# A change to a kernel

A Trainium2 kernel in raw Bass. Each change is traced through the code before it is run; then its result is given, and at the end why.

## The inputs

From the reference program:

~~~python
kernel_name = 'mk_vit_tower_cls_d1_tok_img768_r4_f83ebf'
~~~

The reference program's inputs, by name, type and shape:

~~~text
x: float32 [16, 3, 128, 128]
cls_tok: float32 [1, 1, 192]
L0_tok_W: float32 [192, 768]
L0_tok_b: float32 [192]
L0_attn_qkv_w: float32 [192, 576]
L0_attn_qkv_b: float32 [576]
L0_attn_proj_w: float32 [192, 192]
L0_attn_proj_b: float32 [192]
L0_ffn_Wg: float32 [192, 8]
L0_ffn_bg: float32 [8]
L0_ffn_W1: float32 [8, 192, 768]
L0_ffn_b1: float32 [8, 768]
L0_ffn_W2: float32 [8, 768, 192]
L0_ffn_b2: float32 [8, 192]
~~~

## The kernel

This version passes the check below. Parts that the changes do not touch are left out, as marked.

~~~python
import concourse.bass as bass
from concourse import mybir
from contextlib import ExitStack
F32 = mybir.dt.float32
U32 = mybir.dt.uint32
I32 = mybir.dt.int32
BF16 = mybir.dt.bfloat16
ALU = mybir.AluOpType
ACT = mybir.ActivationFunctionType
AX = mybir.AxisListType
B = 16
C_IN, IMG, PATCH = 3, 128, 16
NPATCH = (IMG // PATCH) ** 2
N = NPATCH + 1
D = 192
DH_, DL_ = 128, D - 128
KT = PATCH * PATCH * C_IN // 128
H, DH = 12, 16
HH = H // 2
CH = HH * DH
VA = DH + 1
XW = N + VA
PAIRS = B // 2
ITERS = 6
E, HID = 8, 768
MT = HID // 128
TILES = PAIRS + 1
NTOK = B * N
ROWS = 128
TOPK = 2
SLOTS = 128
ST = (TOPK * NTOK + E * (SLOTS - 1)) // SLOTS
G = TOPK * TILES
# ... lines 34 to 36 left out
EPS = 1e-5
# ... lines 38 to 40 left out
class Area:
    def __init__(self, tensor):
        self.tensor, self.used = tensor, 0
    def take(self, n):
        self.used += n
        return self.tensor[:, self.used - n:self.used]
    def again(self):
        self.used = 0
def build(nc, xp, cls_tok, tok_w, tok_b, qkv_w, qk_b, v_b, proj_w, proj_b, wg, bg, w1, b1, w2, b2, out):
    ctx = ExitStack()
    with ctx:
        def sb(name, shape, dt=F32):
            return ctx.enter_context(nc.sbuf_tensor(name, shape, dt))
        def sem(name):
            return ctx.enter_context(nc.semaphore(name))
        tokw = sb("tokw", [128, KT, D])
        tokb = sb("tokb", [128, D])
# ... lines 58 to 65 left out
        wg_h = sb("wg_h", [DH_, E])
        wg_l = sb("wg_l", [DL_, E])
        bgb = sb("bgb", [128, E])
        ident = sb("ident", [128, 128])
        ones = sb("ones", [1, N])
        mask = sb("mask", [CH, HH])
        hid = sb("hid", [128, TILES, D])
# ... lines 73 to 80 stand in the diff
        xT_l = sb("xT_l", [DL_, 2, N])
        qT = [front.take(4 * N).rearrange("p (f m n) -> p f m n", f=2, m=2) for s in range(2)]
        kT = [front.take(4 * N)[0:CH].rearrange("p (f m n) -> p f m n", f=2, m=2) for s in range(2)]
        spare = sb("spare", [128, 4 * HH * N])
        kbd = [t.rearrange("p (f m h n) -> p f m h n", f=2, m=2, h=HH) for t in (front.take(4 * HH * N), spare[:, :])]
# ... lines 86 to 91 left out
        wall = sb("wall", [ROWS, B * H, VA])
        csum = sb("csum", [N, B * H])
        mx2 = sb("mx2", [N, 2])
        grow = sb("grow", [1, 4])
# ... lines 96 to 101 stand in the diff
        V = [spare[0:N, HH * N * c:HH * N * (c + 1)].rearrange("p (h n) -> p h n", n=N) for c in range(4)]
        Fin = [area.take(HH * N).rearrange("p (h n) -> p h n", n=N) for c in range(4)]
        den = sb("den", [N, 2, H])
        rden = sb("rden", [N, 2, H])
        ctxv = sb("ctxv", [N, 2, D])
        cT_h = sb("cT_h", [DH_, 2, NPATCH])
# ... lines 108 to 119 stand in the diff
        ysum = area.take(D)
        yout = [area.take(D) for p in range(2)]
# ... lines 122 to 129 stand in the diff
        topf = sb("topf", [128, TILES, TOPK])
        gk = sb("gk", [128, 4, TILES])
        chosen = sb("chosen", [128, TOPK, TILES, E])
# ... lines 133 to 167 left out
        token_of = sb("token_of", [128, 2, TOPK, TILES], BF16)
        npad_row = sb("npad_row", [128, 1])
        tri_e = sb("tri_e", [128, E, E])
        before = sb("before", [128, 128])
        before_b = sb("before_b", [128, 128], BF16)
        ones_b = sb("ones_b", [128, 128], BF16)
        w1h = big[:, 0:E * HID].rearrange("p (e n) -> p e n", e=E)
        w1l = big[0:DL_ + 1, E * HID:2 * E * HID].rearrange("p (e n) -> p e n", e=E)
        w2a = sb("w2a", [128, E, MT * D])
        x2_rows = nc.dram_tensor("x2_rows", (NTOK, D), F32).ap()
        sums = nc.dram_tensor("sums", (NTOK + SLOTS, D), F32).ap()
        sx = [ctx.enter_context(nc.psum_tensor(f"sx{m}", [128, 2, 512], F32)) for m in range(2)]
        bank = [ctx.enter_context(nc.psum_tensor(f"bank{b}", [128, 512], F32)) for b in range(4)]
        half_heads = [sx[m][0:N, :, 0:HH * N].rearrange("p b (h n) -> p b h n", n=N) for m in range(2)]
        gram = [sx[m][0:N, :, 0:HH * XW].rearrange("p b (h n) -> p b h n", n=XW) for m in range(2)]
        HP, HTP = sx
        XP, YP = bank[0], bank[1:3]
        P = [sx[c // 2][0:N, c % 2, 0:HH * N] for c in range(4)]
# ... lines 186 to 196 stand in the diff
            sem(n) for n in ("emb_done", "emb_free", "stat_ok", "mv_ok"))
        eps_ok, sqrt_ok, rstd_ok = (sem(n) for n in ("eps_ok", "sqrt_ok", "rstd_ok"))
        xncls_ok, clsT_done, clsT_ok, xn_ok, xnT_done, xT_ok = (
            sem(n) for n in ("xncls_ok", "clsT_done", "clsT_ok", "xn_ok", "xnT_done", "xT_ok"))
        qk_done, v_done, q_ok, k_ok, kbd_ok, vx_ok = (
            sem(n) for n in ("qk_done", "v_done", "q_ok", "k_ok", "kbd_ok", "vx_ok"))
# ... lines 203 to 209 left out
        t_ok, p1_done, qs_ok, sm_ok, v_ok, p2_done, fin_ok = (
            sems(n, 4) for n in ("t_ok", "p1_done", "qs_ok", "sm_ok", "v_ok", "p2_done", "fin_ok"))
        hb_ok, wv_done, den_ok, rden_ok, ctx_ok, ctxT_done, cT_ok, proj_done, h2_ok, stat2_ok, mv2_ok = (
            sem(n) for n in ("hb_ok", "wv_done", "den_ok", "rden_ok", "ctx_ok", "ctxT_done", "cT_ok", "proj_done",
                             "h2_ok", "stat2_ok", "mv2_ok"))
        eps2_ok, sqrt2_ok, rstd2_ok, x2_ok, x2T_done, x2T_ok = (
            sem(n) for n in ("eps2_ok", "sqrt2_ok", "rstd2_ok", "x2_ok", "x2T_done", "x2T_ok"))
        logit_done, logit_ok, top_ok, topi_ok, topf_ok, gdiff_ok, gexp_ok = (
            sem(n) for n in ("logit_done", "logit_ok", "top_ok", "topi_ok", "topf_ok", "gdiff_ok", "gexp_ok"))
        token_ok, inp_idx_ok, b2_in, ysum_ok, gsplit_ok, found_ok = (
            sem(n) for n in ("token_ok", "inp_idx_ok", "b2_in", "ysum_ok", "gsplit_ok", "found_ok"))
        chosen_ok, count_ok, total_done, rank_done = (
            sem(n) for n in ("chosen_ok", "count_ok", "total_done",
                             "rank_done"))
        sge_ok, in_j_ok, slot_p_ok, in_p_ok, val_ok = (
# ... lines 225 to 232 stand in the diff
            sem(n) for n in ("xe_done", "xe_ok", "l1_done", "h_ok", "hT_done", "hT_ok", "l2_done", "y_ok"))
        block = ctx.enter_context(nc.Block())
# ... lines 235 to 240 stand in the diff
            return [(dram[(2 * t + m) * N + 1:(2 * t + m + 1) * N, :], slice(m * NPATCH, (m + 1) * NPATCH))
                    for m in range(2)]
# ... lines 243 to 272 stand in the diff
        @block.gpsimd
        def _(pool):
            pool.memset(ident[:, :], 0.0).then_inc(ident_zero, 1)
            pool.memset(mask[:, :], 1.0).then_inc(mask_one, 1)
            pool.memset(tri_e[:, :, :], 1.0).then_inc(tri_ok, 1)
            pool.memset(before[:, :], 1.0).then_inc(before_ok, 1)
# ... lines 279 to 281 left out
            for m in range(2):
                pool.wait_ge(eidx_ok, 5 + m)
                pool.iota(i_img[m * NPATCH:(m + 1) * NPATCH, 0:PAIRS], pattern=[[2, PAIRS]], base=m,
                          channel_multiplier=0).then_inc(eidx_ok, 1)
            pool.wait_ge(eidx_ok, 7)
            pool.iota(i_img[:, PAIRS:TILES], pattern=[[0, 1]], base=0, channel_multiplier=1).then_inc(eidx_ok, 1)
            for m in range(2):
                pool.wait_ge(eidx_ok, 8 + m)
                pool.iota(i_tok[m * NPATCH:(m + 1) * NPATCH], pattern=[[0, 1]], base=1,
# ... lines 291 to 298 stand in the diff
            pool.wait_ge(mask_one, 1)
            pool.affine_select(out=mask[:, :], in_=mask[:, :], compare_op=ALU.is_ge, fill=0.0, base=0,
                               pattern=[[-DH, HH]], channel_multiplier=1).then_inc(mask_half, 1)
# ... lines 302 to 306 left out
                               pattern=[[1, E], [-1, E]], channel_multiplier=0).then_inc(tri_ok, 1)
            pool.wait_ge(before_ok, 1)
            pool.affine_select(out=before[:, :], in_=before[:, :], compare_op=ALU.is_ge, fill=0.0, base=-1,
# ... lines 310 to 315 stand in the diff
                    pool.tensor_tensor(
                        kbd[s][0:CH, f], kT[s][:, f].unsqueeze(2).broadcast_to([CH, 2, HH, N]),
                        mask[:, :].unsqueeze(1).unsqueeze(3).broadcast_to([CH, 2, HH, N]), ALU.mult,
# ... lines 319 to 335 left out
            def gather(j):
                if j >= XINS:
                    pool.wait_ge(xe_done, j - XINS + 1)
                pool.indirect_dma_start(out=xin[j % XINS], out_offset=None, in_=x2_rows,
# ... lines 340 to 349 stand in the diff
                    pool.wait_ge(add_out, 16 * j)
                pool.indirect_dma_start(out=sums, out_offset=bass.IndirectOffsetOnAxis(ap=idx_add[:, j:j + 1], axis=0),
                                        in_=yout[j % 2], in_offset=None, compute_op=ALU.add).then_inc(add_out, 16)
# ... lines 353 to 355 left out
        def _(act):
            for dst, src in ((tokb[:, :], tok_b.partition_broadcast(128)),
                             (wqkv_h[:, :], qkv_w[0:DH_, :]), (wqkv_l[:, :], qkv_w[DH_:D, :]),
                             (qkb[:, :], qk_b), (vb[:, :], v_b.partition_broadcast(128)),
                             (wp_h[:, :], proj_w[0:DH_, :]), (wp_l[:, :], proj_w[DH_:D, :]),
                             (pb[:, :], proj_b.partition_broadcast(128)),
                             (wg_h[:, :], wg[0:DH_, :]), (wg_l[:, :], wg[DH_:D, :]),
# ... lines 363 to 370 stand in the diff
            act.wait_ge(clsT_done, 1)
            for k, (dst, rows) in enumerate(((xT_h, DH_), (xT_l, DL_))):
                act.copy(dst[:, :, NPATCH], bank[0][0:rows, k * 16:k * 16 + 2]).then_inc(clsT_ok, 1)
# ... lines 374 to 405 left out
            def attention(i, s, first, more):
                if more:
                    transposed_x(i + 1)
                if not first:
                    transpose_out(i - 1, 1)
                exponential(i, 0)
                if more:
                    qk_out(i + 1, 1 - s)
                if not first:
                    gram_out(i - 1, 1)
                transpose_out(i, 0)
                gram_out(i, 0)
# ... lines 418 to 423 stand in the diff
                attention(2 * ii + 2, 0, False, True)
            attention(PAIRS - 1, 1, False, False)
            transpose_out(PAIRS - 1, 1)
            gram_out(PAIRS - 1, 1)
            def square_out(g):
                for c in range(4):
                    act.wait_ge(p1_done[c], g + 1)
                    act.mul(Qs[c][0:N, :, :].rearrange("p h n -> p (h n)"), P[c], BETA).then_inc(qs_ok[c], 1)
            def context_out(j):
                act.wait_ge(ctxT_done, j + 1)
                for k, (dst, dstc, rows) in enumerate(((cT_h, cTc_h, DH_), (cT_l, cTc_l, DL_))):
                    settled(act)
# ... lines 436 to 456 stand in the diff
                act.wait_ge(xe_done, j + 1)
                if not isinstance(j, int) or j:
                    act.wait_ge(l1_done, j)
                act.copy(xe_h, XP[:, 0:SLOTS]).then_inc(xe_ok, 1)
                act.copy(xe_l[0:DL_], XP[0:DL_, SLOTS:2 * SLOTS]).then_inc(xe_ok, 1)
# ... lines 462 to 473 left out
            hidden_out(ST - 1)
        @block.vector
        def _(dve):
            dve.memset(ones[:, :], 1.0).then_inc(ones_ok, 1)
            dve.memset(mv[:, :, :], 1.0).then_inc(mv_init, 1)
# ... lines 479 to 508 stand in the diff
                    rows = 128 if t < PAIRS else B
                    dve.bn_aggr(dst[0:rows, t, :], stats[0:rows, t, :]).then_inc(mv_sem, 1)
                dve.wait_ge(mv_sem, TILES)
            with dve.Fori(0, PAIRS // 2) as it:
# ... lines 513 to 526 left out
            dve.tensor_scalar(xncls[:, :], hid[0:B, PAIRS, :], mv[0:B, PAIRS, 0:1], rstd[0:B, PAIRS:TILES],
                              ALU.subtract, ALU.mult).then_inc(xncls_ok, 1)
            def normalise(i):
                if not isinstance(i, int) or i:
                    dve.wait_ge(xnT_done, i)
                dve.tensor_scalar(xn[:, :], hid[:, i, :], mv[:, i, 0:1], rstd[:, i:i + 1] if isinstance(i, int) else
# ... lines 533 to 538 stand in the diff
                                  AX.X, ALU.max).then_inc(rmax_ok, 1)
                dve.wait_ge(rmax_ok, 2 * i + m + 1)
# ... lines 541 to 552 left out
            def column_sums(i, m):
                dve.wait_ge(xtv_ok, 2 * i + m + 1)
                settled(dve)
                dve.tensor_reduce(csum[:, bass.ds((2 * i + m) * H, H)], xtv[m][0:N, :, 0:N],
                                  AX.X, ALU.add).then_inc(csum_ok, 1)
            def attention(i, first, norm):
                maximum(i, 0)
                values(i, 0)
                if not first:
# ... lines 562 to 571 stand in the diff
            attention(PAIRS - 2, False, False)
            attention(PAIRS - 1, False, False)
            column_sums(PAIRS - 1, 1)
            dve.wait_ge(csum_ok, B)
# ... lines 576 to 593 left out
            def start(j, c):
                dve.tensor_scalar(T[c][0:N, :, :], gall[:, bass.ds((4 * j + c) * HH, HH), :], cscale[:, 0:1], None,
                                  ALU.mult).then_inc(t_ok[c], 1)
            def middle(g, c):
                dve.wait_ge(qs_ok[c], g + 1)
                dve.scalar_tensor_tensor(Sm[c][0:N, :, :].rearrange("p h n -> p (h n)"),
                                         T[c][0:N, :, :].rearrange("p h n -> p (h n)"), 28.0 * KAPPA, P[c],
                                         ALU.mult, ALU.add).then_inc(sm_ok[c], 1)
            def close(g, c, dst, done):
                dve.wait_ge(p2_done[c], g + 1)
                dve.wait_ge(v_ok[c], g + 1)
                dve.scalar_tensor_tensor(dst[c][0:N, :, :].rearrange("p h n -> p (h n)"),
                                         V[c][:, :, :].rearrange("p h n -> p (h n)"), CV, P[c],
                                         ALU.mult, ALU.add).then_inc(done[c], 1)
            def context(j):
                dve.wait_ge(wv_done, j + 1)
                prod = bank[0][0:N, 0:2 * H * VA].rearrange("p (g v) -> p g v", v=VA)
                dve.tensor_scalar(den[:, :, :].rearrange("p m h -> p (m h)"), prod[:, :, VA - 1],
                                  -0.25 / KAPPA, 1e-8, ALU.mult, ALU.max).then_inc(den_ok, 1)
                dve.wait_ge(den_ok, j + 1)
                dve.reciprocal(rden[:, :, :], den[:, :, :]).then_inc(rden_ok, 1)
                dve.wait_ge(rden_ok, j + 1)
                dve.scalar_tensor_tensor(
# ... lines 617 to 653 stand in the diff
            with dve.Fori(1, PAIRS - 1) as j:
# ... lines 655 to 683 stand in the diff
            dve.tensor_copy(topf[:, :, :], topi[:, :, 0:TOPK]).then_inc(topf_ok, 1)
            dve.wait_ge(topf_ok, 1)
            dve.wait_ge(gexp_ok, 1)
            dve.tensor_scalar(gk[:, 0, :], gk[:, 1, :], 1.0, None, ALU.add).then_inc(gate_step, 1)
# ... lines 688 to 802 left out
        def _(pe):
            def two(dst, st_h, st_l, mv_h, mv_l):
# ... lines 805 to 818 stand in the diff
            pe.transpose(bank[0][:, 0:B], xncls[:, 0:DH_], ident[0:B, 0:B])
            pe.transpose(bank[0][0:DL_, B:2 * B], xncls[:, DH_:D], ident[0:B, 0:B]).then_inc(clsT_done, 1)
            pe.wait_ge(clsT_ok, 2)
            def transpose_x(i):
                pe.wait_ge(xn_ok, i + 1)
                if not isinstance(i, int) or i:
                    pe.wait_ge(xT_ok, 2 * i)
                    pe.wait_ge(k_ok, 2 * i)
                pe.transpose(bank[0][:, 0:128], xn[:, 0:DH_], ident[:, :])
                pe.transpose(bank[0][0:DL_, 128:256], xn[:, DH_:D], ident[:, :]).then_inc(xnT_done, 1)
# ... lines 829 to 843 left out
            def scores(i, s, m):
# ... lines 845 to 850 left out
                for f in range(2):
                    last = pe.matmul(sx[m][0:N, f, 0:HH * N], qT[s][:, f, m, :],
                                     kbd[s][:, f, m, :, :].rearrange("p h n -> p (h n)"), start=True, stop=True)
                last.then_inc(score_done, 1)
            def transposes(i, m):
                pe.wait_ge(exp_ok, 2 * i + m + 1)
                for h in range(H):
                    last = pe.transpose(sx[m][0:N, h // HH, N * (h % HH):N * (h % HH) + N], xexp[m][:, h, :],
                                        ident[0:N, 0:N])
                last.then_inc(xt_done, 1)
            def products(i, m):
                pe.wait_ge(xtv_ok, 2 * i + m + 1)
                pe.wait_ge(vx_ok, 2 * i + m + 1)
                for h in range(H):
# ... lines 865 to 874 stand in the diff
                    project_qk(i + 1)
                if not first:
                    products(i - 1, 1)
                transposes(i, 0)
                if more:
                    project_v(i + 1, 0)
                scores(i, s, 1)
# ... lines 882 to 897 stand in the diff
            pe.wait_ge(ones_ok, 1)
            for a in range(2):
                last = pe.transpose(bank[2][0:1, a * N:a * N + N], mx2[:, a:a + 1], ident[0:N, 0:N])
            last.then_inc(gmaxT_done, 1)
            pe.wait_ge(gscale_ok, 1)
            pe.matmul(bank[2][0:N, 256:257], ones[:, :], grow2[0:1, 1:2], start=True, stop=True).then_inc(gbc_done, 1)
            def square(g, c):
                pe.wait_ge(t_ok[c], g + 1)
                for h in range(HH):
                    last = pe.matmul(P[c][:, N * h:N * h + N], T[c][:, h, :], T[c][:, h, :], start=True, stop=True)
                last.then_inc(p1_done[c], 1)
            def product(g, c):
                pe.wait_ge(qs_ok[c], g + 1)
                pe.wait_ge(sm_ok[c], g + 1)
                for h in range(HH):
                    last = pe.matmul(P[c][:, N * h:N * h + N], Qs[c][:, h, :], Sm[c][:, h, :], start=True, stop=True)
                last.then_inc(p2_done[c], 1)
            def apply(j):
                for c in range(4):
                    pe.wait_ge(fin_ok[c], j + 1)
                    for h in range(HH):
                        n = HH * c + h
                        last = pe.matmul(bank[0][0:N, VA * n:VA * n + VA], Fin[c][:, h, :],
                                         wall[:, bass.ds(2 * H * j + n, 1), :].rearrange("p a v -> p (a v)"),
                                         start=True, stop=True)
                last.then_inc(wv_done, 1)
            def transpose_context(j):
                pe.wait_ge(ctx_ok, j + 1)
                for m in range(2):
                    pe.transpose(bank[1][:, N * m:N * m + N], ctxv[:, m, 0:DH_], ident[0:N, 0:N])
                    last = pe.transpose(bank[1][0:DL_, 130 + N * m:130 + N * m + N], ctxv[:, m, DH_:D],
                                        ident[0:N, 0:N])
                last.then_inc(ctxT_done, 1)
            def project_context(j):
# ... lines 932 to 982 stand in the diff
            rank = bank[1][:, 0:G * E].rearrange("p (g e) -> p g e", e=E)
            pe.matmul(rank, before_b[:, :], chosen_b[:, :, :], start=True, stop=False)
            for g in range(G - 1):
                last = pe.matmul(rank[:, g + 1:G, :], ones_b[:, :],
# ... lines 987 to 989 left out
            def by_slot(dst, values):
                for g in range(G):
                    rows = 128 if g % TILES < PAIRS else B
                    last = pe.matmul(dst, in_p[0:rows, g, :], values[0:rows, g, :], start=(g == 0), stop=(g == G - 1))
# ... lines 994 to 1085 left out
~~~

## The check

Each version is built for the chip and then run in the instruction-level simulator with its race detector on. The run must end, and the outputs must be finite and agree with the reference within bounds. A version can fail by a data race, a semaphore race, a deadlock, NaN or inf, wrong values, a read of memory that it has not written, or a refusal by the build. The simulator fills memory that was never written with NaN and refuses most reads of bytes that still belong to an earlier tile.

## Change 1, to the kernel above

~~~diff
--- before.py
+++ after.py
@@ -73,8 +73,7 @@
         mv = sb("mv", [128, TILES, 2])
         rstd = sb("rstd", [128, TILES])
         stat = sb("stat", [128, TILES, 6])
-        front = Area(sb("front", [128, 2 * (KT * 128 + 2 * H * N + H * XW) + 4 * HH * N + 16 * N]))
-        patch = [front.take(KT * 128).rearrange("p (k n) -> p k n", k=KT) for s in range(2)]
+        front = Area(sb("front", [128, 2 * (2 * H * N + H * XW) + 4 * HH * N + 16 * N]))
         xn = sb("xn", [128, D])
         xncls = sb("xncls", [B, D])
         xT_h = sb("xT_h", [DH_, 2, N])
@@ -96,6 +95,8 @@
         grow2 = sb("grow2", [1, 2])
         cscale = sb("cscale", [N, 1])
         area = Area(sb("area", [ROWS, 16 * HH * N]))
+        patch = [area.take(KT * 128).rearrange("p (k n) -> p k n", k=KT) for t in range(PAIRS)]
+        area.again()
         T = [area.take(HH * N).rearrange("p (h n) -> p h n", n=N) for c in range(4)]
         Qs = [area.take(HH * N).rearrange("p (h n) -> p h n", n=N) for c in range(4)]
         Sm = [area.take(HH * N).rearrange("p (h n) -> p h n", n=N) for c in range(4)]
@@ -108,12 +109,12 @@
         cT_l = sb("cT_l", [DL_, 2, NPATCH])
         cTc_h = sb("cTc_h", [DH_, B])
         cTc_l = sb("cTc_l", [DL_, B])
-        mv2 = sb("mv2", [128, TILES, 2])
-        rstd2 = sb("rstd2", [128, TILES])
-        stat2 = sb("stat2", [128, TILES, 6])
+        stat2 = sb("stat2", [128, 2, 6])
+        mv2 = sb("mv2", [128, 2, 2])
+        std2 = sb("std2", [128, 2])
+        rstd2 = sb("rstd2", [128, 2])
         area.again()
         front.again()
-        x2 = area.take(TILES * D).rearrange("p (t d) -> p t d", d=D)
         hs = area.take(HID)
         hT = area.take(HID).rearrange("p (m n) -> p m n", m=MT)
         xin = [area.take(D) for p in range(XINS)]
@@ -122,8 +123,9 @@
         xe_h = area.take(SLOTS)
         xe_l = area.take(SLOTS)[0:DL_ + 1]
         b2t = front.take(E * D).rearrange("p (e d) -> p e d", e=E)
-        x2T_h = front.take(NTOK)
-        x2T_l = front.take(NTOK)[0:DL_]
+        x2 = [front.take(D) for k in range(2)]
+        x2T_h = front.take(128)
+        x2T_l = front.take(128)[0:DL_]
         logit = sb("logit", [128, TILES, E])
         top = sb("top", [128, TILES, 8])
         topi = sb("topi", [128, TILES, 8], U32)
@@ -186,11 +188,11 @@
         def sems(prefix, n):
             return [sem(f"{prefix}{k}") for k in range(n)]
         w_in, consts_in = sem("w_in"), sem("consts_in")
-        patch_in, cls_in = sems("patch_in", 2), sem("cls_in")
+        patch_in, cls_in = sems("patch_in", PAIRS), sem("cls_in")
         ident_zero, ident_ok, mask_one, mask_half, mask_ok, eidx_ok, tri_ok, before_ok = (
             sem(n) for n in ("ident_zero", "ident_ok", "mask_one", "mask_half", "mask_ok", "eidx_ok", "tri_ok",
                              "before_ok"))
-        zero_ok, tiles_zero = sem("zero_ok"), sem("tiles_zero")
+        zero_ok, rows_zero, tiles_zero = sem("zero_ok"), sem("rows_zero"), sem("tiles_zero")
         ones_ok, mv_init, qbs_ok, logit_zero = (
             sem(n) for n in ("ones_ok", "mv_init", "qbs_ok", "logit_zero"))
         emb_done, emb_free, stat_ok, mv_ok = (
@@ -225,8 +227,8 @@
             sem(n) for n in ("sge_ok", "in_j_ok", "slot_p_ok", "in_p_ok", "val_ok"))
         inv_done, pad_ok, idx_ok, gslot_ok, tcmp_ok, texp_ok, texpi_ok, xones_ok = (
             sem(n) for n in ("inv_done", "pad_ok", "idx_ok", "gslot_ok", "tcmp_ok", "texp_ok", "texpi_ok", "xones_ok"))
-        w2_in, w1_in, x2_out, sums_init, add_out, out_done = (
-            sem(n) for n in ("w2_in", "w1_in", "x2_out", "sums_init", "add_out", "out_done"))
+        w2_in, w1_in, rows_out, add_out, out_done = (
+            sem(n) for n in ("w2_in", "w1_in", "rows_out", "add_out", "out_done"))
         get_in = sems("get_in", XINS)
         scale_step, place_step, gate_step = (sem(n) for n in ("scale_step", "place_step", "gate_step"))
         xe_done, xe_ok, l1_done, h_ok, hT_done, hT_ok, l2_done, y_ok = (
@@ -235,6 +237,8 @@
         CONSTS = 11 * 16
         def settled(eng):
             eng.wait_ge(consts_in, CONSTS)
+        def rows_before(t):
+            return 16 + 64 * t
         def by_row(dram, t):
             if t == PAIRS:
                 return [(dram[0:NTOK, :].rearrange("(i n) d -> i n d", n=N)[:, 0, :], slice(0, B))]
@@ -243,30 +247,34 @@
         @block.sync
         def _(sp):
             sp.dma_start(tokw[:, :, :], tok_w).then_inc(w_in, 16)
-            sp.dma_start(patch[0][:, :, :], xp[0]).then_inc(patch_in[0], 16)
-            sp.dma_start(patch[1][:, :, :], xp[1]).then_inc(patch_in[1], 16)
+            for t in range(PAIRS):
+                sp.dma_start(patch[t][:, :, :], xp[t]).then_inc(patch_in[t], 16)
             sp.dma_start(hid[0:B, PAIRS, :], cls_tok[0, 0:1, :].partition_broadcast(B)).then_inc(cls_in, 16)
-            with sp.Fori(1, PAIRS // 2) as it:
-                for p in range(2):
-                    sp.wait_ge(emb_done, 2 * it + p - 1)
-                    sp.dma_start(patch[p][:, :, :], xp[2 * it + p]).then_inc(patch_in[p], 16)
+            sp.wait_ge(emb_done, PAIRS)
             sp.dma_start(w2a[:, :, :], w2).then_inc(w2_in, 16)
+            sp.wait_ge(consts_in, CONSTS)
+            sp.dma_start(sums[NTOK:NTOK + SLOTS, :], tokb[:, :]).then_inc(rows_out, 16)
             for c in range(4):
-                sp.wait_ge(t_ok[c], ITERS * (PAIRS - 1) + 1)
-            sp.dma_start(w1h, w1[:, 0:DH_, :].rearrange("e p n -> p e n")).then_inc(w1_in, 16)
-            sp.dma_start(w1l[0:DL_], w1[:, DH_:D, :].rearrange("e p n -> p e n")).then_inc(w1_in, 16)
-            sp.dma_start(w1l[DL_:DL_ + 1], b1.rearrange("e n -> (e n)").unsqueeze(0).rearrange(
-                "a (e n) -> a e n", e=E)).then_inc(w1_in, 16)
+                sp.wait_ge(t_ok[c], 1)
             sp.dma_start(b2t, b2.rearrange("e d -> (e d)").partition_broadcast(128).rearrange(
                 "p (e d) -> p e d", e=E)).then_inc(b2_in, 16)
-            for t in range(TILES):
+            def token_rows(t):
                 sp.wait_ge(x2_ok, t + 1)
                 for rows, part in by_row(x2_rows, t):
-                    sp.dma_start(rows, x2[part, t, :]).then_inc(x2_out, 16)
-            for t in range(TILES):
+                    sp.dma_start(rows, x2[t // PAIRS][part, :]).then_inc(rows_out, 16)
                 for rows, part in by_row(sums, t):
-                    sp.dma_start(rows, hid[part, t, :]).then_inc(sums_init, 16)
-            sp.dma_start(sums[NTOK:NTOK + SLOTS, :], hid[:, 0, :]).then_inc(sums_init, 16)
+                    sp.dma_start(rows, hid[part, t, :]).then_inc(rows_out, 16)
+            for t in range(PAIRS - 1):
+                token_rows(t)
+                if t == PAIRS - 3:
+                    for c in range(4):
+                        sp.wait_ge(t_ok[c], ITERS * (PAIRS - 1) + 1)
+                    sp.dma_start(w1h, w1[:, 0:DH_, :].rearrange("e p n -> p e n")).then_inc(w1_in, 16)
+                    sp.dma_start(w1l[0:DL_], w1[:, DH_:D, :].rearrange("e p n -> p e n")).then_inc(w1_in, 16)
+                    sp.dma_start(w1l[DL_:DL_ + 1], b1.rearrange("e n -> (e n)").unsqueeze(0).rearrange(
+                        "a (e n) -> a e n", e=E)).then_inc(w1_in, 16)
+            for t in (PAIRS - 1, PAIRS):
+                token_rows(t)
             sp.wait_ge(add_out, 16 * ST)
             sp.dma_start(out.rearrange("b n d -> (b n) d"), sums[0:NTOK, :]).then_inc(out_done, 16)
             sp.wait_ge(out_done, 16)
@@ -291,8 +299,6 @@
                           channel_multiplier=1).then_inc(eidx_ok, 1)
             pool.wait_ge(eidx_ok, 10)
             pool.iota(i_pad, pattern=[[0, 1]], base=NTOK, channel_multiplier=1).then_inc(eidx_ok, 1)
-            for tile in T + Qs + Sm + Fin:
-                pool.memset(tile[:, :, :], 0.0).then_inc(tiles_zero, 1)
             pool.wait_ge(ident_zero, 1)
             pool.affine_select(out=ident[:, :], in_=ident[:, :], compare_op=ALU.not_equal, fill=1.0, base=0,
                                pattern=[[-1, 128]], channel_multiplier=1).then_inc(ident_ok, 1)
@@ -310,6 +316,15 @@
                                pattern=[[1, 128]], channel_multiplier=-1).then_inc(before_ok, 1)
             pool.wait_ge(eidx_ok, 11)
             pool.tensor_copy(iota_f[:, :], iota_i[:, :]).then_inc(eidx_ok, 1)
+            pool.wait_ge(eidx_ok, 12)
+            for s in range(2):
+                pool.memset(qT[s][CH:ROWS], 0.0).then_inc(rows_zero, 1)
+                pool.memset(kbd[s][CH:ROWS], 0.0).then_inc(rows_zero, 1)
+            pool.wait_ge(rows_zero, 4)
+            pool.memset(wall[:, :, :], 0.0).then_inc(rows_zero, 1)
+            pool.wait_ge(emb_done, PAIRS)
+            for tile in T + Qs + Sm + Fin:
+                pool.memset(tile[:, :, :], 0.0).then_inc(tiles_zero, 1)
             def spread_k(i, s):
                 pool.wait_ge(k_ok, 2 * i + 2)
                 for f in range(2):
@@ -340,10 +355,9 @@
                                         in_offset=bass.IndirectOffsetOnAxis(ap=idx_get[:, j:j + 1], axis=0),
                                         ).then_inc(get_in[j % XINS], 16)
             pool.wait_ge(idx_ok, 2)
-            pool.wait_ge(x2_out, 16 * (2 * PAIRS + 1))
+            pool.wait_ge(rows_out, rows_before(PAIRS) + 32)
             for j in range(XINS):
                 gather(j)
-            pool.wait_ge(sums_init, 16 * (2 * PAIRS + 2))
             for j in range(ST):
                 pool.wait_ge(y_ok, j + 1)
                 if j:
@@ -363,8 +377,6 @@
                              (bgb[:, :], bg.partition_broadcast(128))):
                 act.dma_start(dst, src).then_inc(consts_in, 16)
             act.wait_ge(consts_in, CONSTS)
-            act.wait_ge(zero_ok, 7)
-            act.wait_ge(tiles_zero, 16)
             act.mul(qbs[:, :], qkb[:, 0:2], DH ** -0.5).then_inc(qbs_ok, 1)
             act.wait_ge(eps_ok, 1)
             act.activation(rstd[:, :], rstd[:, :], ACT.Sqrt).then_inc(sqrt_ok, 1)
@@ -418,6 +430,8 @@
                 exponential(i, 1)
             transposed_x(0)
             qk_out(0, 0)
+            act.wait_ge(rows_zero, 5)
+            act.wait_ge(zero_ok, 2)
             attention(0, 0, True, True)
             with act.Fori(0, PAIRS // 2 - 1) as ii:
                 attention(2 * ii + 1, 1, False, True)
@@ -436,21 +450,31 @@
                     src = bank[1][0:rows, 130 * k:130 * k + 130].rearrange("p (m n) -> p m n", m=2)
                     act.copy(dst[:, :, :], src[:, :, 0:NPATCH]).then_inc(cT_ok, 1)
                     act.copy(dstc[:, bass.ds(2 * j, 2)], src[:, :, NPATCH]).then_inc(cT_ok, 1)
+            act.wait_ge(tiles_zero, 16)
             with act.Fori(0, ITERS) as g:
                 square_out(g)
-            with act.Fori(1, PAIRS) as j:
-                with act.Fori(0, ITERS) as it:
-                    square_out(ITERS * j + it)
-                context_out(j - 1)
-            context_out(PAIRS - 1)
-            act.wait_ge(eps2_ok, 1)
-            act.activation(rstd2[:, :], rstd2[:, :], ACT.Sqrt).then_inc(sqrt2_ok, 1)
-            for t in range(TILES):
-                rows = 128 if t < PAIRS else B
+            def deviation(t, k):
+                act.wait_ge(eps2_ok, t + 1)
+                settled(act)
+                act.activation(std2[:, k:k + 1], std2[:, k:k + 1], ACT.Sqrt).then_inc(sqrt2_ok, 1)
+            def transposed_x2(t, rows):
                 act.wait_ge(x2T_done, t + 1)
                 for k, (dst, r) in enumerate(((x2T_h, DH_), (x2T_l, DL_))):
-                    act.copy(dst[:, 128 * t:128 * t + rows],
-                             bank[t % 2][0:r, 128 * k:128 * k + rows]).then_inc(x2T_ok, 1)
+                    act.copy(dst[:, 0:rows], bank[3][0:r, 128 * k:128 * k + rows]).then_inc(x2T_ok, 1)
+            with act.Fori(1, PAIRS) as j:
+                for it in range(ITERS):
+                    square_out(ITERS * j + it)
+                    if it == 1:
+                        context_out(j - 1)
+                    if it == 3:
+                        deviation(j - 1, 0)
+                    if it == 4:
+                        transposed_x2(j - 1, 128)
+            context_out(PAIRS - 1)
+            deviation(PAIRS - 1, 0)
+            deviation(PAIRS, 1)
+            transposed_x2(PAIRS - 1, 128)
+            transposed_x2(PAIRS, B)
             act.wait_ge(gdiff_ok, 1)
             act.activation(gk[:, 1, :], gk[:, 0, :], ACT.Exp).then_inc(gexp_ok, 1)
             def tokens_out(j):
@@ -479,30 +503,14 @@
             dve.memset(mv2[:, :, :], 1.0).then_inc(mv_init, 1)
             dve.memset(chosen[:, :, :, :], 0.0).then_inc(mv_init, 1)
             dve.memset(ones_b[:, :], 1.0).then_inc(mv_init, 1)
-            dve.wait_ge(before_ok, 2)
-            dve.tensor_copy(before_b[:, :], before[:, :]).then_inc(mv_init, 1)
-            dve.wait_ge(eidx_ok, 12)
-            for r in range(TOPK):
-                dve.tensor_copy(token_of[:, 0, r, :], timg).then_inc(token_ok, 1)
-            dve.memset(token_of[:, 1, :, PAIRS:TILES], 0.0).then_inc(token_ok, 1)
-            dve.tensor_copy(token_of[:, 1, :, 0:PAIRS], ttok.unsqueeze(2).broadcast_to([128, TOPK, PAIRS]),
-                            ).then_inc(token_ok, 1)
-            dve.wait_ge(token_ok, 4)
-            dve.tensor_scalar(npad_row[:, :], pad_row, -1.0, None, ALU.mult).then_inc(pad_ok, 1)
             dve.memset(logit[:, :, :], 0.0).then_inc(logit_zero, 1)
             for m in range(2):
                 dve.memset(xtv[m][:, :, :], 0.0).then_inc(emb_free, 1)
-            for s in range(2):
-                dve.memset(qT[s][CH:ROWS], 0.0).then_inc(zero_ok, 1)
-                dve.memset(kbd[s][CH:ROWS], 0.0).then_inc(zero_ok, 1)
-            dve.memset(wall[:, :, :], 0.0).then_inc(zero_ok, 1)
             dve.wait_ge(emb_free, 2)
             for m in range(2):
                 dve.memset(xtv[m][0:N, :, XW - 1:XW], 1.0).then_inc(zero_ok, 1)
             dve.wait_ge(consts_in, CONSTS)
-            dve.wait_ge(mv_init, 5)
-            dve.wait_ge(tiles_zero, 16)
-            dve.wait_ge(zero_ok, 7)
+            dve.wait_ge(mv_init, 4)
             def mean_variance(stats, dst, stats_sem, mv_sem):
                 dve.wait_ge(stats_sem, TILES)
                 for t in range(TILES):
@@ -533,6 +541,16 @@
                                   rstd[:, bass.ds(i, 1)], ALU.subtract, ALU.mult).then_inc(xn_ok, 1)
             normalise(0)
             normalise(1)
+            dve.wait_ge(before_ok, 2)
+            dve.tensor_copy(before_b[:, :], before[:, :]).then_inc(before_ok, 1)
+            dve.wait_ge(eidx_ok, 12)
+            for r in range(TOPK):
+                dve.tensor_copy(token_of[:, 0, r, :], timg).then_inc(token_ok, 1)
+            dve.memset(token_of[:, 1, :, PAIRS:TILES], 0.0).then_inc(token_ok, 1)
+            dve.tensor_copy(token_of[:, 1, :, 0:PAIRS], ttok.unsqueeze(2).broadcast_to([128, TOPK, PAIRS]),
+                            ).then_inc(token_ok, 1)
+            dve.wait_ge(token_ok, 4)
+            dve.tensor_scalar(npad_row[:, :], pad_row, -1.0, None, ALU.mult).then_inc(pad_ok, 1)
             def maximum(i, m):
                 dve.wait_ge(score_done, 2 * i + m + 1)
                 dve.tensor_reduce(rmax[:, m, :].rearrange("p (f h) -> p f h", f=2), half_heads[m],
@@ -562,10 +580,11 @@
                     column_sums(i - 1, 1)
                     dve.wait_ge(gram_done, 2 * i)
                 values(i, 1)
+                if norm:
+                    normalise(i + 2)
                 maximum(i, 1)
                 column_sums(i, 0)
-                if norm:
-                    normalise(i + 2)
+            dve.wait_ge(zero_ok, 2)
             attention(0, True, True)
             with dve.Fori(1, PAIRS - 2) as i:
                 attention(i, False, True)
@@ -617,37 +636,62 @@
                     ctxv[:, :, :].rearrange("p m (h d) -> p (m h) d", d=DH), prod[:, :, 0:DH], -0.25 / KAPPA,
                     rden[:, :, :].rearrange("p m h -> p (m h)").unsqueeze(2).broadcast_to([N, 2 * H, DH]),
                     ALU.mult, ALU.mult).then_inc(ctx_ok, 1)
-            def residual(j, rows):
-                dve.wait_ge(proj_done, j + 1)
-                dve.tensor_tensor(hid[0:rows, j, :], bank[2][0:rows, 0:D], hid[0:rows, j, :],
+            def residual(t, k, rows):
+                dve.wait_ge(proj_done, t + 1)
+                dve.tensor_tensor(hid[0:rows, t, :], bank[2][0:rows, 0:D], hid[0:rows, t, :],
                                   ALU.add).then_inc(h2_ok, 1)
-                dve.wait_ge(h2_ok, j + 1)
+                dve.wait_ge(h2_ok, t + 1)
                 settled(dve)
-                dve.bn_stats(stat2[0:rows, j, :], hid[0:rows, j, :]).then_inc(stat2_ok, 1)
+                dve.bn_stats(stat2[0:rows, k, :], hid[0:rows, t, :]).then_inc(stat2_ok, 1)
+            def variance(t, k, rows):
+                dve.wait_ge(stat2_ok, t + 1)
+                settled(dve)
+                dve.bn_aggr(mv2[0:rows, k, :], stat2[0:rows, k, :]).then_inc(mv2_ok, 1)
+                dve.wait_ge(mv2_ok, t + 1)
+                dve.tensor_scalar(std2[0:rows, k:k + 1], mv2[0:rows, k, 1:2], EPS, None, ALU.add).then_inc(eps2_ok, 1)
+            def layer_norm(t, k, rows):
+                dve.wait_ge(sqrt2_ok, t + 1)
+                settled(dve)
+                dve.reciprocal(rstd2[0:rows, k:k + 1], std2[0:rows, k:k + 1]).then_inc(rstd2_ok, 1)
+                dve.wait_ge(rstd2_ok, t + 1)
+                if k == 0:
+                    dve.wait_ge(rows_out, rows_before(t))
+                settled(dve)
+                dve.tensor_scalar(x2[k][0:rows, :], hid[0:rows, t, :], mv2[0:rows, k, 0:1], rstd2[0:rows, k:k + 1],
+                                  ALU.subtract, ALU.mult).then_inc(x2_ok, 1)
+            def logits(t, rows):
+                dve.wait_ge(logit_done, t + 1)
+                dve.tensor_tensor(logit[0:rows, t, :], bank[3][0:rows, 256:256 + E], bgb[0:rows, :],
+                                  ALU.add).then_inc(logit_ok, 1)
             def pair(j, tail, more):
                 g0 = ITERS * j
-                for c in range(4):
-                    middle(g0, c)
-                for c in range(4):
-                    close(g0, c, T, t_ok)
+                def step(g, dst, done, last):
+                    for c in range(4):
+                        middle(g, c)
+                    if last and more:
+                        for c in range(4):
+                            dve.wait_ge(sm_ok[c], g0 + ITERS)
+                            start(j + 1, c)
+                    for c in range(4):
+                        close(g, c, dst, done)
+                if not tail:
+                    with dve.Fori(0, ITERS - 1) as it:
+                        step(g0 + it, T, t_ok, False)
+                else:
+                    for it in range(ITERS - 1):
+                        step(g0 + it, T, t_ok, False)
+                        if it == 0:
+                            context(j - 1)
+                        if it == 2:
+                            residual(j - 1, 0, 128)
+                            variance(j - 1, 0, 128)
+                        if it == 3:
+                            layer_norm(j - 1, 0, 128)
+                step(g0 + ITERS - 1, Fin, fin_ok, True)
                 if tail:
-                    context(j - 1)
-                with dve.Fori(1, ITERS - 1) as it:
-                    for c in range(4):
-                        middle(g0 + it, c)
-                    for c in range(4):
-                        close(g0 + it, c, T, t_ok)
-                for c in range(4):
-                    middle(g0 + ITERS - 1, c)
-                for c in range(4):
-                    if more:
-                        dve.wait_ge(sm_ok[c], g0 + ITERS)
-                        start(j + 1, c)
-                for c in range(4):
-                    close(g0 + ITERS - 1, c, Fin, fin_ok)
-                if tail:
-                    residual(j - 1, 128)
+                    logits(j - 1, 128)
             dve.wait_ge(hb_ok, 2)
+            dve.wait_ge(tiles_zero, 16)
             for c in range(4):
                 start(0, c)
             pair(0, False, True)
@@ -655,29 +699,25 @@
                 pair(j, True, True)
             pair(PAIRS - 1, True, False)
             context(PAIRS - 1)
-            residual(PAIRS - 1, 128)
-            residual(PAIRS, B)
-            mean_variance(stat2, mv2, stat2_ok, mv2_ok)
-            dve.tensor_scalar(rstd2[:, :], mv2[:, :, 1], EPS, None, ALU.add).then_inc(eps2_ok, 1)
-            dve.wait_ge(sqrt2_ok, 1)
-            dve.reciprocal(rstd2[:, :], rstd2[:, :]).then_inc(rstd2_ok, 1)
-            dve.wait_ge(rstd2_ok, 1)
-            for t in range(TILES):
-                rows = 128 if t < PAIRS else B
-                dve.tensor_scalar(x2[0:rows, t, :], hid[0:rows, t, :], mv2[0:rows, t, 0:1],
-                                  rstd2[0:rows, t:t + 1], ALU.subtract, ALU.mult).then_inc(x2_ok, 1)
-            dve.wait_ge(logit_done, 1)
+            def greatest(tiles):
+                for t in tiles:
+                    dve.max(top[:, t, :], logit[:, t, :]).then_inc(top_ok, 1)
+                dve.wait_ge(top_ok, tiles[-1] + 1)
+                for t in tiles:
+                    dve.max_index(topi[:, t, :], top[:, t, :], logit[:, t, :]).then_inc(topi_ok, 1)
             dve.wait_ge(logit_zero, 1)
-            lp = bank[3][:, 0:TILES * E].rearrange("p (t e) -> p t e", e=E)
-            dve.tensor_tensor(logit[:, 0:PAIRS, :], lp[:, 0:PAIRS, :],
-                              bgb[:, :].unsqueeze(1).broadcast_to([128, PAIRS, E]), ALU.add).then_inc(logit_ok, 1)
-            dve.tensor_tensor(logit[0:B, PAIRS, :], lp[0:B, PAIRS, :], bgb[0:B, :], ALU.add).then_inc(logit_ok, 1)
-            dve.wait_ge(logit_ok, 2)
-            for t in range(TILES):
-                dve.max(top[:, t, :], logit[:, t, :]).then_inc(top_ok, 1)
-            dve.wait_ge(top_ok, TILES)
-            for t in range(TILES):
-                dve.max_index(topi[:, t, :], top[:, t, :], logit[:, t, :]).then_inc(topi_ok, 1)
+            dve.wait_ge(logit_ok, PAIRS - 1)
+            greatest(range(PAIRS - 1))
+            residual(PAIRS - 1, 0, 128)
+            residual(PAIRS, 1, B)
+            variance(PAIRS - 1, 0, 128)
+            variance(PAIRS, 1, B)
+            layer_norm(PAIRS - 1, 0, 128)
+            layer_norm(PAIRS, 1, B)
+            logits(PAIRS - 1, 128)
+            logits(PAIRS, B)
+            dve.wait_ge(logit_ok, TILES)
+            greatest(range(PAIRS - 1, TILES))
             dve.tensor_tensor(gk[:, 0, :], top[:, :, 1], top[:, :, 0], ALU.subtract).then_inc(gdiff_ok, 1)
             dve.memset(xe_l[DL_:DL_ + 1], 1.0).then_inc(xones_ok, 1)
             dve.wait_ge(topi_ok, TILES)
@@ -805,14 +845,13 @@
                 pe.matmul(dst, st_h, mv_h, start=True, stop=False)
                 return pe.matmul(dst, st_l, mv_l, start=False, stop=True)
             pe.wait_ge(w_in, 16)
-            with pe.Fori(0, PAIRS // 2) as it:
-                for p in range(2):
-                    pe.wait_ge(patch_in[p], 16 * it + 16)
-                    pe.wait_ge(emb_free, 2 * it + p + 1)
-                    for k in range(KT):
-                        last = pe.matmul(bank[p][:, 0:D], patch[p][:, k, :], tokw[:, k, :],
-                                         start=(k == 0), stop=(k == KT - 1))
-                    last.then_inc(emb_done, 1)
+            for t in range(PAIRS):
+                pe.wait_ge(patch_in[t], 16)
+                pe.wait_ge(emb_free, t + 1)
+                for k in range(KT):
+                    last = pe.matmul(bank[t % 2][:, 0:D], patch[t][:, k, :], tokw[:, k, :],
+                                     start=(k == 0), stop=(k == KT - 1))
+                last.then_inc(emb_done, 1)
             pe.wait_ge(ident_ok, 1)
             pe.wait_ge(consts_in, CONSTS)
             pe.wait_ge(xncls_ok, 1)
@@ -865,10 +904,8 @@
                     last = pe.matmul(sx[m][0:N, h // HH, XW * (h % HH):XW * (h % HH) + XW],
                                      xtv[m][:, h, 0:N], xtv[m][:, h, :], start=True, stop=True)
                 last.then_inc(gram_done, 1)
-            def attention(i, s, first, more):
+            def attention(i, s, first, more, more2):
                 scores(i, s, 0)
-                if more:
-                    transpose_x(i + 1)
                 if not first:
                     transposes(i - 1, 1)
                 if more:
@@ -882,16 +919,22 @@
                 products(i, 0)
                 if more:
                     project_v(i + 1, 1)
+                if more2:
+                    transpose_x(i + 2)
             transpose_x(0)
             project_qk(0)
             project_v(0, 0)
             project_v(0, 1)
-            pe.wait_ge(zero_ok, 7)
-            attention(0, 0, True, True)
-            with pe.Fori(0, PAIRS // 2 - 1) as ii:
-                attention(2 * ii + 1, 1, False, True)
-                attention(2 * ii + 2, 0, False, True)
-            attention(PAIRS - 1, 1, False, False)
+            transpose_x(1)
+            pe.wait_ge(rows_zero, 5)
+            pe.wait_ge(zero_ok, 2)
+            attention(0, 0, True, True, True)
+            with pe.Fori(0, PAIRS // 2 - 2) as ii:
+                attention(2 * ii + 1, 1, False, True, True)
+                attention(2 * ii + 2, 0, False, True, True)
+            attention(PAIRS - 3, 1, False, True, True)
+            attention(PAIRS - 2, 0, False, True, False)
+            attention(PAIRS - 1, 1, False, False, False)
             transposes(PAIRS - 1, 1)
             products(PAIRS - 1, 1)
             pe.wait_ge(gmax_ok, 2)
@@ -932,51 +975,49 @@
                 pe.wait_ge(cT_ok, 4 * j + 4)
                 two(bank[2][:, 0:D], cT_h[:, :, :].rearrange("p m n -> p (m n)"),
                     cT_l[:, :, :].rearrange("p m n -> p (m n)"), wp_h[:, :], wp_l[:, :]).then_inc(proj_done, 1)
-            def pair(j, tail):
-                g0 = ITERS * j
+            def transpose_x2(t, k, rows):
+                pe.wait_ge(x2_ok, t + 1)
+                pe.transpose(bank[3][:, 0:rows], x2[k][0:rows, 0:DH_], ident[0:rows, 0:rows])
+                pe.transpose(bank[3][0:DL_, 128:128 + rows], x2[k][0:rows, DH_:D],
+                             ident[0:rows, 0:rows]).then_inc(x2T_done, 1)
+            def router(t, rows):
+                pe.wait_ge(x2T_ok, 2 * t + 2)
+                two(bank[3][0:rows, 256:256 + E], x2T_h[:, 0:rows], x2T_l[:, 0:rows],
+                    wg_h[:, :], wg_l[:, :]).then_inc(logit_done, 1)
+            pe.wait_ge(tiles_zero, 16)
+            with pe.Fori(0, ITERS) as g:
                 for c in range(4):
-                    if tail:
-                        pe.wait_ge(fin_ok[c], j)
-                    square(g0, c)
-                if tail:
-                    apply(j - 1)
+                    square(g, c)
                 for c in range(4):
-                    product(g0, c)
-                with pe.Fori(1, ITERS - 1) as it:
+                    product(g, c)
+            with pe.Fori(1, PAIRS) as j:
+                for it in range(ITERS):
                     for c in range(4):
-                        square(g0 + it, c)
+                        if it == 0:
+                            pe.wait_ge(fin_ok[c], j)
+                        square(ITERS * j + it, c)
+                    if it == 0:
+                        apply(j - 1)
+                    if it == 1:
+                        transpose_context(j - 1)
+                    if it == 2:
+                        project_context(j - 1)
+                    if it == 4:
+                        transpose_x2(j - 1, 0, 128)
+                    if it == 5:
+                        router(j - 1, 128)
                     for c in range(4):
-                        product(g0 + it, c)
-                for c in range(4):
-                    square(g0 + ITERS - 1, c)
-                if tail:
-                    transpose_context(j - 1)
-                for c in range(4):
-                    product(g0 + ITERS - 1, c)
-                if tail:
-                    project_context(j - 1)
-            pair(0, False)
-            with pe.Fori(1, PAIRS) as j:
-                pair(j, True)
+                        product(ITERS * j + it, c)
             apply(PAIRS - 1)
             transpose_context(PAIRS - 1)
             project_context(PAIRS - 1)
             pe.wait_ge(h2_ok, PAIRS)
             two(bank[2][0:B, 0:D], cTc_h[:, :], cTc_l[:, :], wp_h[:, :], wp_l[:, :]).then_inc(proj_done, 1)
-            for t in range(TILES):
-                rows = 128 if t < PAIRS else B
-                pe.wait_ge(x2_ok, t + 1)
-                if t >= 2:
-                    pe.wait_ge(x2T_ok, 2 * (t - 1))
-                pe.transpose(bank[t % 2][:, 0:rows], x2[0:rows, t, 0:DH_], ident[0:rows, 0:rows])
-                pe.transpose(bank[t % 2][0:DL_, 128:128 + rows], x2[0:rows, t, DH_:D],
-                             ident[0:rows, 0:rows]).then_inc(x2T_done, 1)
-            for t in range(TILES):
-                cols = slice(128 * t, 128 * t + (128 if t < PAIRS else B))
-                pe.wait_ge(x2T_ok, 2 * t + 2)
-                last = two(bank[3][0:cols.stop - cols.start, E * t:E * t + E], x2T_h[:, cols], x2T_l[:, cols],
-                           wg_h[:, :], wg_l[:, :])
-            last.then_inc(logit_done, 1)
+            transpose_x2(PAIRS - 1, 0, 128)
+            router(PAIRS - 1, 128)
+            pe.wait_ge(logit_ok, PAIRS)
+            transpose_x2(PAIRS, 1, B)
+            router(PAIRS, B)
             pe.wait_ge(count_ok, 1)
             pe.matmul(bank[2][:, 0:E], ones_b[:, :], count_b[:, :], start=True, stop=True).then_inc(total_done, 1)
             pe.wait_ge(chosen_ok, 2 * TOPK + 1)
~~~

### Trace

1. The diff in order.
- `front` loses 2·768 columns. `patch` becomes eight tiles in `area`, followed by `area.again()`.
- `stat2`, `mv2` and `rstd2` shrink to two columns; `std2` [128, 2] is new. `x2` becomes two tiles in `front`, and `x2T_*` is 128 wide.
- Semaphores: `patch_in` ×8, `rows_zero` new, `rows_out` replaces `x2_out` and `sums_init`, and `rows_before(t)` = 16+64t.
- SP: all patch loads up front, `sums` tail taken from `tokb`, `token_rows` per tile, w1 loads moved between tiles.
- Pool: zeroes `qT`, `kbd`, `wall`, and later T/Qs/Sm/Fin after `emb_done`. Gather wait is now on `rows_out`.
- ACT: `deviation` and `transposed_x2` inside the pair loop, plus moved waits.
- DVE: constant setup moved, memsets removed, `normalise` earlier, layer norm per tile inside `pair`, `greatest` in two parts.
- PE: embedding unrolled, `transpose_x` one pair earlier, x2 transposes and router in bank 3, loop rewritten.

2. Space in the areas. `patch` takes 8·6·128 = 6144 columns of `area`'s 16·6·65 = 6240, so it fits. In the reused `front`, `b2t`, `x2` and `x2T_*` take 1536 + 384 + 256 = 2176 of 7688. No growth there is a concern.

3. Does the zeroing of T hit live patches? `pool.wait_ge(emb_done, PAIRS)` precedes the memsets, and each `emb_done` comes from the last matmul on one patch. PE, ACT and DVE all wait `tiles_zero` 16 before first use of those tiles. Closed by that wait.

4. Does `b2t`, `x2` or `x2T` overwrite live attention buffers? `front` columns 0..1039 are `qT`/`kT` and 1040..2599 are `kbd[0]`. `b2t` waits `t_ok[c]` ≥ 1. The first `start` follows `hb_ok` and the global scale; the scale depends on every gram product, hence on PE having passed every `scores`. Closed.

5. `rows_out` counts. The tail DMA gives 16 and each token tile gives two x2 and two sums DMAs, 64. `layer_norm(0)` waits 16, `layer_norm(6)` waits 400, `layer_norm(7)` waits 464. `token_rows(t)` cannot issue before `x2_ok` t+1, which follows that wait, so no later increment can fill it. The class tile adds 32, giving 560 = `rows_before(8) + 32`, which Pool waits for. The tail rows come from `tokb` after `consts_in`, so they are written.

6. Could SP's wait between tiles lock the pipeline? After `token_rows(5)` SP waits `t_ok` ≥ 43. Each pair gives six increments, so 43 is `start(7)`, issued in the last step of pair 6. DVE needs `rows_out` 400 only in pair 7, from tiles 0..5 already issued. No cycle.

7. Pair loop at j=1. DVE runs step 0, then `context(0)`, needing `wv_done` 1; PE's `apply(0)` precedes its products of step 0. PE's transpose at step 1 waits `ctx_ok`, which DVE gives before `middle` of step 1. ACT squares step 1, then `context_out(0)`. PE projects at step 2, and DVE's residual and variance come after step 2. ACT's `deviation` at step 3 waits `eps2_ok` 1, already issued. `layer_norm` follows step 3; PE transposes at step 4, ACT copies at step 4, PE's router is at step 5 after its squares, and DVE's `logits` ends the pair. j=7 has the same order. No deadlock.

8. Bank 3: can `transpose_x2(t+1)` meet DVE's read of tile t's logits? In the loop `x2_ok` t+2 comes from DVE after `logits(t)` in a strict FIFO. At the end `layer_norm(PAIRS, 1, B)` precedes `logits(PAIRS - 1, 128)`, so `x2_ok` alone would not suffice; `pe.wait_ge(logit_ok, PAIRS)` before the class transpose closes that. `x2T_h` is rewritten only after `x2T_done`, issued behind the previous router on PE.

9. Earlier `transpose_x`. `normalise(2)` in `attention(0)` waits `xnT_done` 2, and `transpose_x(1)` now runs before `attention(0)`. `Fori(0, 2)` covers pairs 1..4, then 5, 6 and 7 are explicit; the last transpose is `transpose_x(7)` in pair 5. `mv_init` drops to 4: mv, mv2, chosen, ones_b. `zero_ok` is 2 from the xtv columns and `rows_zero` is 5. Hidden lines waiting on these names cannot be checked.

10. New name `std2`: who writes its bytes before the first read? The only DVE writer is `dve.tensor_scalar(std2[0:rows, k:k + 1], mv2[0:rows, k, 1:2], EPS, ...)`. For k=0 rows is 128, so column 0 is complete. For the class tile the call is `variance(PAIRS, 1, B)`, so column 1 gets partitions 0..15 only.

11. The reader is ACT: `act.activation(std2[:, k:k + 1], std2[:, k:k + 1], ACT.Sqrt)`, called as `deviation(PAIRS, 1)`. It takes partitions 0..127 of column 1, so 16..127 are read. Is there a memset? The memsets printed are mv, mv2, chosen, ones_b, logit and xtv. `std2` is a new name, so any line naming it must be an added line, and none initialises it. The old code was safe because `tensor_scalar(rstd2[:, :], mv2[:, :, 1], ...)` wrote every partition from a `mv2` preset to 1.0; the preset remains but the new add covers only `rows`.

12. Does the value reach an output? `layer_norm(PAIRS, 1, B)` takes the reciprocal of `std2[0:16, 1:2]` only, so the 112 bad partitions are dropped. The read itself still happens, on every schedule: ACT reaches `deviation(8, 1)` once `eps2_ok` is 9, and those bytes hold the NaN fill.

13. Remaining places. `area` reuse by `hs`, `hT` and `xin` begins only after routing, behind `logit_done` 9, when PE has finished with T, Qs, Sm and Fin. `before_b` now increments `before_ok` to 3; Pool's wait of 1 can only be met by Pool, because DVE first waits 2. Its PE reader stands behind later DVE increments.

14. Ranking. No ordering fault or cycle was found on the printed lines. The unwritten rows of `std2` are certain on every schedule. The expected failure is the Sqrt over 128 partitions of column 1, of which 112 were never written; a report as NaN on the way is the neighbouring possibility, with the same cause.

Verdict before the run: it reads memory that it has not written, or goes out of bounds (chance of passing: 6 in 100).

### Result

The version read memory that it had not written, or went out of bounds.

~~~text
RuntimeError: Attempt to read data for sbuf tensor std2 (id: 50) accessed memory that's partially uninitialized
~~~

## Trying a fix

Steps 10 to 12 found this. The message names `std2`, partly uninitialised: `variance(PAIRS, 1, B)` fills 16 of column 1's 128 partitions before the Sqrt of `deviation(PAIRS, 1)` reads them all. The repair gives `deviation` the row count its neighbours already take.

~~~diff
--- before.py
+++ after.py
@@ -454,8 +454,8 @@
             with act.Fori(0, ITERS) as g:
                 square_out(g)
-            def deviation(t, k):
+            def deviation(t, k, rows):
                 act.wait_ge(eps2_ok, t + 1)
                 settled(act)
-                act.activation(std2[:, k:k + 1], std2[:, k:k + 1], ACT.Sqrt).then_inc(sqrt2_ok, 1)
+                act.activation(std2[0:rows, k:k + 1], std2[0:rows, k:k + 1], ACT.Sqrt).then_inc(sqrt2_ok, 1)
             def transposed_x2(t, rows):
                 act.wait_ge(x2T_done, t + 1)
@@ -468,10 +468,10 @@
                         context_out(j - 1)
                     if it == 3:
-                        deviation(j - 1, 0)
+                        deviation(j - 1, 0, 128)
                     if it == 4:
                         transposed_x2(j - 1, 128)
             context_out(PAIRS - 1)
-            deviation(PAIRS - 1, 0)
-            deviation(PAIRS, 1)
+            deviation(PAIRS - 1, 0, 128)
+            deviation(PAIRS, 1, B)
             transposed_x2(PAIRS - 1, 128)
             transposed_x2(PAIRS, B)
~~~

The Sqrt of the class tile now covers partitions 0 to 15, exactly those that `variance` writes and `layer_norm` reads; column 0 keeps its 128. No semaphore count, wait or space total changes. The other class-tile calls already carry `B`, and `logit` is zeroed before its full-height reads. The remaining risk is a later fault in routing or in left-out lines that the stop at `std2` hid, so a pass is likely but not certain. Chance of passing: 84 in 100.

The patched version passed the check.

The pass confirms that the Sqrt of the class tile was the faulty read: column 0 keeps its 128 rows, so only `deviation(PAIRS, 1, B)` behaves differently. The check found no second fault behind the stop; the patched version was not run on a chip. This is a cure that adds no order and gives up no overlap and no part of the change.

## Why change 1 failed

The deciding rule, no read of unwritten memory, comes from the check and the message. The kernel before the change was protected: `mv2` was preset to 1.0 and `tensor_scalar(rstd2[:, :], mv2[:, :, 1], EPS, ...)` wrote every partition. Change 1 kept the preset and lost the full-width write. By the code only the checker objects: `layer_norm` discards the stray roots on a chip too (not run).

The trace in hindsight. The forecast was right. Steps 10 and 11 decided it, and 12 gave the discarded partitions. Step 11's "The memsets printed are mv, mv2, chosen, ones_b, logit and xtv" is incomplete: `ones`, `token_of` and `xe_l` are also memset on DVE, and Pool memsets `ident`, `mask`, `wall` and others; none touches `std2`. Step 7's "already issued" is not shown: DVE issues `variance` after the closes that release step 3's squares, so ACT may have to wait; no cycle follows. The patched version ran to its end, which supports steps 6 and 7 and also bears out steps 9 and 13, which rested partly on left-out lines, such as those that raise `idx_ok`.

To carry over. When a full-width intermediate is replaced by a new buffer written per tile, compare the rows of each write with the rows of each read for the short last tile, and check whether a preset has to move to the new name.
